# A change to a kernel

A Trainium2 kernel in Tile for eight cores. Each change is traced through the code before it is run; then its result is given, and at the end why.

## The inputs

From the reference program:

~~~python
kernel_name = 'mk_sandwich_d1_jaxref_r8_d1d55c'
~~~

The reference program's inputs, by name, type and shape, before any split over the cores:

~~~text
L0_attn_x: bfloat16 [4, 1024, 128]
L0_attn_W_dq: bfloat16 [128, 32]
L0_attn_W_uq: bfloat16 [32, 128]
L0_attn_W_dkv: bfloat16 [128, 32]
L0_attn_W_uk: bfloat16 [32, 128]
L0_attn_W_uv: bfloat16 [32, 128]
L0_attn_W_o: bfloat16 [128, 128]
L0_ffn_wqkv: bfloat16 [2, 128, 1536]
L0_ffn_q_scale: bfloat16 [2, 64]
L0_ffn_k_scale: bfloat16 [2, 64]
L0_ffn_wo: bfloat16 [2, 512, 128]
L0_ffn_ln_g: bfloat16 [2, 128]
L0_ffn_ln_b: bfloat16 [2, 128]
L0_ffn_w1: bfloat16 [2, 128, 682]
L0_ffn_b1: bfloat16 [2, 682]
L0_ffn_w2: bfloat16 [2, 341, 128]
L0_ffn_b2: bfloat16 [2, 128]
~~~

## The kernel

This version passes the check below.

~~~python
import ml_dtypes
import numpy as np
import concourse.bass as bass
from concourse import mybir
BF = mybir.dt.bfloat16
F32 = mybir.dt.float32
ACT = mybir.ActivationFunctionType
ALU = mybir.AluOpType
S = 1024
T = 580
BASE1 = 448
NEG = -1e30
CHUNKS = [(0, 256), (256, 324)]
SAFE = 2.0 ** 58
NFL = 24
def input_shard_spec():
    return {
        "L0_attn_x": (("core_a", "core_b"), None, None),
        "L0_attn_W_uq": (None, "hbm"),
        "L0_attn_W_uk": (None, "hbm"),
        "L0_attn_W_uv": (None, "hbm"),
    }
def _tables():
    D = 64
    half_idx = np.arange(0, D, 2, dtype=np.float64)
    inv = 1.0 / 10000.0 ** (half_idx / D)
    base = (half_idx + 0.4 * D) / (1.4 * D)
    out = np.zeros((2, 4, 128, T), np.float64)
    for h in range(2):
        t = np.arange(T) + h * BASE1
        f = inv[:, None] * t[None, :]
        power = (t - 512) / 32.0
        sc = base[:, None] ** power[None, :]
        c, s = np.cos(f), np.sin(f)
        cq = np.concatenate([c * sc, c * sc], 0)
        sq = np.concatenate([-s * sc, s * sc], 0)
        ck = np.concatenate([c / sc, c / sc], 0)
        sk = np.concatenate([-s / sc, s / sc], 0)
        for i, a in enumerate((cq, sq, ck, sk)):
            out[h, i] = np.concatenate([a, a], 0)
    return out.astype(ml_dtypes.bfloat16)
def _consts():
    ident = np.eye(128)
    r = np.arange(64)[:, None]
    q = np.arange(64)[None, :]
    cur = np.where(q >= r, 0.0, NEG)
    prev = np.where(r >= q, 0.0, NEG)
    none = np.full((64, 64), NEG)
    ev, od, ev0 = np.concatenate([cur, prev]), np.concatenate([prev, cur]), np.concatenate([cur, none])
    rep = lambda m: np.tile(m[:, None, :], (1, 4, 1)).reshape(128, 256)
    mask = np.concatenate([rep(ev), rep(od)], 1)
    mask0 = np.concatenate([rep(ev0), rep(od)], 1)
    k = np.arange(128)[:, None]
    tri = np.where(k <= np.arange(128)[None, :], 1.0, 0.0)
    selg = np.zeros((128, 256))
    selg[:64, 14] = 1
    selg[64:, 15] = 1
    etop = np.zeros((128, 128))
    etop[:64, :64] = np.eye(64)
    ebot = ident - etop
    onesp = np.zeros((128, 4, 32))
    for a in range(4):
        onesp[:, a, 8 * a:8 * a + 8] = 1
    c = np.concatenate([ident, tri, onesp.reshape(128, 128), np.zeros((128, 128)), etop, ebot, np.ones((128, 128)), mask, mask0, selg], 1)
    selb = np.zeros((128, 8, 128))
    for t in range(8):
        selb[2 * t, t, :64] = 1
        selb[2 * t + 1, t, 64:] = 1
    return c.astype(ml_dtypes.bfloat16), selb.reshape(128, 1024).astype(ml_dtypes.bfloat16)
def kernel(tc, ins, outs):
    nc = tc.nc
    out = outs[0]
    g = {k.replace("L0_attn_", "a_").replace("L0_ffn_", "f_"): v for k, v in ins.items()}
    PE, DVE, AC, PL, SP = nc.tensor, nc.vector, nc.scalar, nc.gpsimd, nc.sync
    mm = PE.matmul
    pid = nc.partition_id()
    half = pid % 2
    tab_np = _tables()
    cst_np, selb_np = _consts()
    tab_d = nc.inline_tensor(tab_np, name="ropetab")
    cst_d = nc.inline_tensor(cst_np, name="cst")
    selb_d = nc.inline_tensor(selb_np, name="selbt")
    x = g["a_x"]
    BLK = [(b * 128, min(128, T - b * 128)) for b in range(5)]
    import contextlib
    st = contextlib.ExitStack()
    with st:
        cp = st.enter_context(tc.sbuf_pool(name="const", bufs=1))
        wk = st.enter_context(tc.sbuf_pool(name="work", bufs=3))
        sm = st.enter_context(tc.sbuf_pool(name="small", bufs=4))
        def ct(shape, name, dt=BF):
            return cp.tile(shape, dt, name=name)
        st1 = contextlib.ExitStack()
        p1 = st1.enter_context(tc.sbuf_pool(name="attn", bufs=1))
        def ct1(shape, name, dt=BF):
            return p1.tile(shape, dt, name=name)
        xall = ct1([128, 8, 128], "xall")
        SP.dma_start(out=xall[:, 0:4, :], in_=x[0, 0:512, :].rearrange("(b p) c -> p b c", p=128))
        wd = ct1([128, 64], "wd")
        AC.dma_start(out=wd[:, 0:32], in_=g["a_W_dq"][:, :])
        AC.dma_start(out=wd[:, 32:64], in_=g["a_W_dkv"][:, :])
        cst = ct([128, cst_np.shape[1]], "cst")
        SP.dma_start(out=cst[:, 0:512], in_=cst_d[:, 0:512])
        wu = ct1([64, 64], "wu")
        AC.dma_start(out=wu[0:32, :], in_=g["a_W_uq"][:, :])
        AC.dma_start(out=wu[32:64, :], in_=g["a_W_uk"][:, :])
        wuv = ct1([64, 64], "wuv")
        AC.dma_start(out=wuv[32:64, :], in_=g["a_W_uv"][:, :])
        SP.dma_start(out=xall[:, 4:8, :], in_=x[0, 512:1024, :].rearrange("(b p) c -> p b c", p=128))
        cs_ = lambda i: cst[:, 128 * i:128 * i + 128]
        ident, tri, zer, etop, ebot, ones = cs_(0), cs_(1), cs_(3), cs_(4), cs_(5), cs_(6)
        onesp = cs_(2).rearrange("p (t c) -> p t c", c=32)
        tri2 = tri.unsqueeze(1).to_broadcast([128, 2, 128])
        maskA, mask0, selg = cst[:, 896:1408], cst[:, 1408:1920], cst[:, 1920:2176]
        eps = ct([128, 1], "eps", F32)
        DVE.memset(eps[:], 1e-5)
        FL = ct([128, NFL], "FL", F32)
        PL.memset(FL[:], 1.0)
        fcol = iter(range(NFL))
        def cell(p0, p1):
            i = next(fcol)
            return FL[p0:p1, i:i + 1]
        zf = ct([128, 512], "zf")
        DVE.memset(zf[:], 0)
        wup = ct1([64, 2, 128], "wup")
        DVE.memset(wup[:], 0)
        VP = ct1([128, 8, 8, 32], "VP")
        PL.memset(VP[:, 0:4], 0)
        PL.memset(VP[:, 4:8], 0)
        for p0 in (0, 32):
            w_ = wu[p0:p0 + 32, :].rearrange("p (a j d) -> p a j d", a=2, d=8)
            A_ = wup[p0:p0 + 32, 0, :].rearrange("p (j s) -> p j s", s=32)
            B_ = wup[p0:p0 + 32, 1, :].rearrange("p (j s) -> p j s", s=32)
            DVE.tensor_copy(out=A_[:, :, 0:8], in_=w_[:, 0, :, :])
            DVE.tensor_copy(out=B_[:, 2:4, 0:8], in_=w_[:, 1, 0:2, :])
            DVE.tensor_copy(out=B_[:, 0:2, 0:8], in_=w_[:, 1, 2:4, :])
        def rstd_of(mv, n, m=128, nm=None):
            r = sm.tile([128, 8], F32, name=nm or "rstd", bufs=2 if nm else 4)
            AC.activation(out=r[0:m, 0:n], in_=mv[0:m, 0:n, 1], func=ACT.Ln, bias=eps[0:m, :])
            AC.activation(out=r[0:m, 0:n], in_=r[0:m, 0:n], func=ACT.Exp, scale=-0.5)
            return r
        def stats(src, mv, i, m):
            bs = sm.tile([128, 6], F32, name="bnst")
            DVE.bn_stats(out=bs[0:m, :], in_=src)
            DVE.bn_aggr(out=mv[0:m, i, :], in_=bs[0:m, :])
        def lnorm_block(src, m, dst, mv, r, i):
            DVE.tensor_scalar(out=dst, in0=src, scalar1=mv[0:m, i, 0:1], scalar2=r[0:m, i:i + 1], op0=ALU.subtract, op1=ALU.mult)
        AC.preload_act_table_set("natural_log_exp_and_others")
        SL = 1028
        QT = ct1([128, 2, S], "QT")
        KT = ct1([128, 2, S], "KT")
        every = ct([64, 8, SL], "every")
        OT = ct([64, SL], "OT")
        xnT = ct1([128, S], "xnT")
        cT = ct1([64, S], "cT")
        DVE.memset(OT[:, S:SL], 0)
        def load_rest():
            L = {}
            L["xown"] = xown = ct([128, 5, 128], "xown")
            SP.dma_start(out=xown[:, 0:4, :], in_=x[0, bass.ds(half * BASE1, 512), :].rearrange("(b p) c -> p b c", p=128))
            SP.dma_start(out=xown[0:64, 4, :], in_=x[0, bass.ds(half * BASE1 + 512, 64), :])
            SP.dma_start(out=xown[64:68, 4, :], in_=x[0, 576:580, :])
            L["woa"] = woa = ct([64, 2, 128], "woa")
            SP.dma_start(out=woa[:], in_=g["a_W_o"][:, :].rearrange("(r p) c -> p r c", p=64))
            SP.dma_start(out=cst[:, 512:2176], in_=cst_d[:, 512:2176])
            L["selb"] = ct([128, 1024], "selb")
            SP.dma_start(out=L["selb"][:], in_=selb_d[:, :])
            qk4 = ct([4, 64], "qk4")
            SP.dma_start(out=qk4[0:2, :], in_=g["f_q_scale"][:, :])
            SP.dma_start(out=qk4[2:4, :], in_=g["f_k_scale"][:, :])
            vec6 = ct([6, 128], "vec6")
            SP.dma_start(out=vec6[0:2, :], in_=g["f_ln_g"][:, :])
            SP.dma_start(out=vec6[2:4, :], in_=g["f_ln_b"][:, :])
            SP.dma_start(out=vec6[4:6, :], in_=g["f_b2"][:, :])
            b1r = ct([2, 682], "b1r")
            SP.dma_start(out=b1r[:], in_=g["f_b1"][:, :])
            tabs = ct([128, 4, T], "tabs")
            SP.dma_start(out=tabs[:], in_=tab_d[bass.ds(half, 1), :, :, :].rearrange("o k p t -> p (o k) t"))
            for nm, shp in (("wq", [128, 1536]), ("wsw", [128, 16, 2, 32]), ("wo", [128, 4, 128]), ("w1", [128, 682]), ("w2", [114, 3, 128])):
                L[nm] = [ct(shp, f"{nm}{l}") for l in range(2)]
            for l in range(2):
                SP.dma_start(out=L["wq"][l][:], in_=g["f_wqkv"][l, :, :])
                wv_ = L["wq"][l][:, 0:1024].rearrange("p (h two d) -> p h two d", two=2, d=32)
                PL.tensor_copy(out=L["wsw"][l][:, :, 0, :], in_=wv_[:, :, 1, :])
                PL.tensor_copy(out=L["wsw"][l][:, :, 1, :], in_=wv_[:, :, 0, :])
                SP.dma_start(out=L["wo"][l][:], in_=g["f_wo"][l, :, :].rearrange("(c p) n -> p c n", p=128))
                SP.dma_start(out=L["w1"][l][:], in_=g["f_w1"][l, :, :])
                SP.dma_start(out=L["w2"][l][0:114, 0:2, :], in_=g["f_w2"][l, 0:228, :].rearrange("(c p) n -> p c n", p=114))
                SP.dma_start(out=L["w2"][l][0:113, 2, :], in_=g["f_w2"][l, 228:341, :])
                SP.dma_start(out=L["w2"][l][113:114, 2, :], in_=g["f_b2"][l:l + 1, :])
            svd = ct([4, 2, 2, 64], "svd")
            for r in range(2):
                DVE.tensor_copy(out=svd[:, 0, r, :], in_=qk4[:])
                DVE.tensor_copy(out=svd[:, 1, r, 0:32], in_=qk4[:, 32:64])
                DVE.tensor_copy(out=svd[:, 1, r, 32:64], in_=qk4[:, 0:32])
            vp = pgt([128, 64])
            mm(vp[:, 0:4], lhsT=svd[:, 0, :, :].rearrange("p r d -> p (r d)"), rhs=ident[0:4, 0:4], start=True, stop=True)
            mm(vp[:, 4:8], lhsT=svd[:, 1, :, :].rearrange("p r d -> p (r d)"), rhs=ident[0:4, 0:4], start=True, stop=True)
            mm(vp[:, 8:14], lhsT=vec6[:], rhs=ident[0:6, 0:6], start=True, stop=True)
            i = 14
            for h2 in range(2):
                for (o_, n_) in HC:
                    mm(vp[0:n_, i:i + 2], lhsT=b1r[:, 341 * h2 + o_:341 * h2 + o_ + n_], rhs=ident[0:2, 0:2], start=True, stop=True)
                    i += 2
            vt_ = ct([128, 32], "vecT", F32)
            DVE.tensor_copy(out=vt_[:, 0:14], in_=vp[:, 0:14])
            DVE.tensor_copy(out=vt_[0:113, 14:26], in_=vp[0:113, 14:26])
            DVE.tensor_copy(out=vt_[96:114, 14:18], in_=vp[96:114, 14:18])
            DVE.tensor_copy(out=vt_[96:114, 20:24], in_=vp[96:114, 20:24])
            L["col"] = lambda i: vt_[:, i:i + 1]
            L["tabl"] = [ct([128, 4, T], "tabl0"), tabs]
            for l in range(2):
                for i, c_ in enumerate((l, 4 + l, 2 + l, 6 + l)):
                    DVE.tensor_scalar(out=L["tabl"][l][:, i, :], in0=tabs[:, i, :], scalar1=vt_[:, c_:c_ + 1], scalar2=None, op0=ALU.mult)
            return L
        HC = [(0, 114), (114, 114), (228, 113)]
        cc_ctx = []
        with tc.psum_pool(name="ps1", bufs=1) as ps1:
            def spt(shape=[128, 2, 512], dt=F32):
                return ps1.tile(shape, dt, name="sp", bufs=3)
            def pgt(shape=[128, 512], dt=F32):
                return ps1.tile(shape, dt, name="pg", bufs=1)
            def stats4(hb):
                mv = sm.tile([128, 4, 2], F32, name="mv1")
                for b in range(4):
                    stats(xall[:, 4 * hb + b, :], mv, b, 128)
                return mv, rstd_of(mv, 4)
            def norm4(hb, mv, r):
                xn = p1.tile([128, 4, 128], BF, name="xn", bufs=2)
                for b in range(4):
                    lnorm_block(xall[:, 4 * hb + b, :], 128, xn[:, b, :], mv, r, b)
                return xn
            def vcopy(hb, vp_):
                for a in range(2):
                    for j in range(4):
                        DVE.tensor_copy(out=VP[:, 4 * hb:4 * hb + 4, 4 * a + j, 8 * j:8 * j + 8], in_=vp_[:, :, 32 * a + 8 * j:32 * a + 8 * j + 8])
            def vmm(hb, vp_):
                for b in range(4):
                    mm(vp_[:, b, :], lhsT=cT[32:64, 512 * hb + 128 * b:512 * hb + 128 * b + 128], rhs=wuv[32:64, :], start=True, stop=True)
            def side1():
                cs = slice(512, 1024)
                mv, r = stats4(1)
                yield
                xn = norm4(1, mv, r)
                yield
                tp = pgt([128, 512], BF)
                for b in range(4):
                    PE.transpose(tp[:, 128 * b:128 * b + 128], xn[:, b, :], ident)
                DVE.tensor_copy(out=xnT[:, cs], in_=tp[:])
                yield
                cps = pgt([64, 512])
                mm(cps[:], lhsT=wd[:], rhs=xnT[:, cs], start=True, stop=True)
                DVE.tensor_copy(out=cT[:, cs], in_=cps[:])
                yield
                for ab in range(2):
                    for p0, dst in ((0, QT), (32, KT)):
                        pp = pgt()
                        mm(pp[:], lhsT=wup[p0:p0 + 32, ab, :], rhs=cT[p0:p0 + 32, cs], start=True, stop=True)
                        DVE.tensor_copy(out=dst[:, ab, cs], in_=pp[:])
                        yield
                vp_ = pgt([128, 4, 64])
                vmm(1, vp_)
                vcopy(1, vp_)
                yield
            def attn1(qc, od, side):
                units = []
                nkb = 4 * (qc + 1)
                for kb in range(nkb):
                    q0 = max(0, 128 * kb - 512 * qc)
                    n = 512 - q0
                    if n > 256:
                        for j in range(4):
                            units.append((kb, [(0, 0, 0, j), (1, 0, 1, j)], n, q0))
                    else:
                        for r in (0, 2):
                            units.append((kb, [(0, 0, 0, r), (1, 0, 0, r + 1), (0, 1, 1, (r + 2) % 4), (1, 1, 1, (r + 3) % 4)], n, q0))
                sps, pts = {}, {}
                def do_s(i):
                    kb, hs, n, q0 = units[i]
                    sp = spt()
                    if True:
                        for bk, jj, ab, j in hs:
                            rt = (j + 2 * ab) % 4
                            rr = slice(32 * rt, 32 * rt + 32)
                            mm(sp[:, bk, jj * n:jj * n + n], lhsT=KT[rr, ab, 128 * kb:128 * kb + 128], rhs=QT[rr, ab, 512 * qc + q0:512 * qc + 512], start=True, stop=True, tile_position=(32 * rt, 0))
                    nj = len(hs) // 2
                    nn = n * nj
                    pt = p1.tile([128, 2, 512], BF, name="pt", bufs=4)
                    AC.activation(out=pt[:, :, 0:nn], in_=sp[:, :, 0:nn], func=ACT.Exp, scale=float(1.0 / np.sqrt(8.0)))
                    if kb >= 4 * qc:
                        for jj in range(nj):
                            v = pt[:, :, jj * n:jj * n + 128]
                            DVE.tensor_tensor(out=v, in0=v, in1=tri2, op=ALU.mult)
                    pts[i] = pt
                def do_pv(i):
                    kb, hs, n, q0 = units[i]
                    pt = pts.pop(i)
                    seen = set()
                    for bk, jj, ab, j in hs:
                        fl = dict(start=(i == 0), stop=(i == len(units) - 1 and (len(hs) == 2 or bk == 1)))
                        rhs = pt[:, bk, jj * n:jj * n + n]
                        mm(od[32 * ab:32 * ab + 32, q0:512], lhsT=VP[:, kb, 4 * ab + j, :], rhs=rhs, tile_position=(0, 32 * ab), **fl)
                        mm(od[64 + 32 * ab:96 + 32 * ab, q0:512], lhsT=onesp[:, j, :], rhs=rhs, tile_position=(0, 64 + 32 * ab), **fl)
                    if i < len(units) - 1:
                        nf = 128 if qc else 512 if n == 128 else 256
                        mm(od[0:32, 512 - nf:512], lhsT=zf[:, 0:32], rhs=zf[:, 0:nf], start=False, stop=False, skip_group_check=True, tile_position=(0, 0))
                N = len(units)
                for i in range(min(3, N)):
                    do_s(i)
                for i in range(5):
                    mm(od[:, :], lhsT=zf[:, 0:128], rhs=zf[:], start=True, stop=True, skip_group_check=True)
                for i in range(N):
                    do_pv(i)
                    if i + 3 < N:
                        do_s(i + 3)
                    if side is not None:
                        next(side, None)
            def norm_out(qc, od):
                ld = p1.tile([64, 512], F32, name="ld", bufs=2)
                AC.activation(out=ld[:], in_=od[64:128, :], func=ACT.Ln)
                AC.activation(out=ld[:], in_=ld[:], func=ACT.Exp, scale=-1.0, accum_out=cell(0, 64))
                DVE.tensor_tensor(out=OT[:, 512 * qc:512 * qc + 512], in0=od[0:64, :], in1=ld[:], op=ALU.mult)
                DVE.tensor_reduce(out=cell(64, 128), in_=od[64:128, :], axis=mybir.AxisListType.X, op=ALU.add)
            with tc.manual_schedule(engines={mybir.EngineType.PE}):
                wf = ps1.tile([128, 512], F32, name="od", bufs=1)
                def fill(k, n=512):
                    for _ in range(k):
                        mm(wf[:, 0:n], lhsT=zf[:, 0:128], rhs=zf[:, 0:n], start=True, stop=True)
                mv, r = stats4(0)
                xn = norm4(0, mv, r)
                tp = spt([128, 512], BF)
                cs = slice(0, 512)
                fill(13)
                for b in range(4):
                    PE.transpose(tp[:, 128 * b:128 * b + 128], xn[:, b, :], ident)
                    fill(1, 256)
                DVE.tensor_copy(out=xnT[:, cs], in_=tp[:])
                fill(2)
                cps = spt([64, 512])
                mm(cps[:], lhsT=wd[:], rhs=xnT[:, cs], start=True, stop=True)
                DVE.tensor_copy(out=cT[:, cs], in_=cps[:])
                fill(3)
                for ab in range(2):
                    for p0, dst in ((0, QT), (32, KT)):
                        pp = spt([128, 512])
                        mm(pp[:], lhsT=wup[p0:p0 + 32, ab, :], rhs=cT[p0:p0 + 32, cs], start=True, stop=True)
                        e = DVE.tensor_copy if p0 == 0 else AC.copy
                        e(out=dst[:, ab, cs], in_=pp[:])
                    fill(2)
                vp_ = pgt([128, 4, 64])
                vmm(0, vp_)
                vcopy(0, vp_)
                fill(2)
                od0 = ps1.tile([128, 512], F32, name="od", bufs=1)
                attn1(0, od0, side1())
                norm_out(0, od0)
                L = load_rest()
                od1 = pgt()
                attn1(1, od1, None)
                norm_out(1, od1)
                wf = ps1.tile([128, 512], F32, name="od", bufs=1)
                fill(18)
        with tc.collective(replica_groups=[list(range(8))], shared_outs=[every[:]], sems=2) as cc:
            i0 = cc.remote_dma_broadcast_einops(every[:, :, 0:512], OT[:, 0:512], remote_sem=cc.sems[0], repeat="R p f -> S p R f")
            i1 = cc.remote_dma_broadcast_einops(every[:, :, 512:SL], OT[:, 512:SL], remote_sem=cc.sems[1], repeat="R p f -> S p R f")
            cc.wait_inc(cc.sems[0], i0, acquire=[every[:, :, 0:512]])
            cc.wait_inc(cc.sems[1], i1, acquire=[every[:, :, 512:SL]])
        st1.close()
        p2 = st.enter_context(tc.sbuf_pool(name="layers", bufs=1))
        def ct2(shape, name, dt=BF):
            return p2.tile(shape, dt, name=name)
        xown, woa, selb, b2r, col = L["xown"], L["woa"], L["selb"], None, L["col"]
        wq, wsw, wo, w1, w2, tabl = (L[k] for k in ("wq", "wsw", "wo", "w1", "w2", "tabl"))
        lng = lambda l: col(8 + l)
        lnb = lambda l: col(10 + l)
        b2c = lambda l: col(12 + l)
        b1 = lambda l, i, n: col(14 + 2 * i + l)[0:n, :]
        ps = st.enter_context(tc.psum_pool(name="ps2", bufs=1))
        def pst(shape, dt=F32, name="mb", bufs=2):
            return ps.tile(shape, dt, name=name, bufs=bufs)
        XS = [ct2([128, 64 + T + 2], f"XS{l}") for l in range(2)]
        kT = [ct2([128, 4, 64 + T], f"kT{l}") for l in range(2)]
        qT = [ct2([128, 4, T], f"qT{l}") for l in range(2)]
        VO = [ct2([128, 5, 512], f"VO{l}") for l in range(2)]
        VE = [ct2([128, 6, 512], f"VE{l}") for l in range(2)]
        OTn = [ct2([128, 4, 1 + T], f"OTn{l}") for l in range(2)]
        hT2 = [ct2([128, T], f"hT2{l}") for l in range(2)]
        uT = [ct2([114, 3, T], f"uT{l}") for l in range(2)]
        z1 = ct2([128, 5, 128], "z1", F32)
        for l in range(2):
            PL.memset(XS[l][:, 0:65], 0)
            PL.memset(XS[l][:, 64 + T:66 + T], 0)
            PL.memset(kT[l][:, :, 0:64], 0)
            PL.memset(OTn[l][:, :, 0:1], 0)
            PL.memset(VE[l][64:128, 0, :], 0)
            PL.memset(uT[l][96:114, 2, :], 1.0)
        pp_ = PE.partition_id()
        ebase = (pp_ // 2) * (2 * SL) + (pp_ % 2) * BASE1
        evf = every[:].rearrange("p r f -> p (r f)")
        x1 = ct2([128, 5, 128], "x1", F32)
        def cblks(c):
            u0, n = CHUNKS[c]
            return [(b, ub, m) for b, (ub, m) in enumerate(BLK) if u0 <= ub < u0 + n]
        xst = {}
        xs_ = {}
        def y_mm():
            xa = pst([128, 512], name="ss", bufs=1)
            xb = pst([128, 2, 512], name="sp", bufs=1)
            xs_["ys"] = ys = [xa[:, 0:128], xa[:, 128:256], xb[:, 0, 0:128], xb[:, 0, 128:256], xb[:, 1, 0:128]]
            xs_["a"] = [sm.tile([128, 3, 2], F32, name="mvk", bufs=2) for _ in range(2)]
            xs_["b"] = [sm.tile([128, 3, 2], F32, name="mvd") for _ in range(2)]
            for mv in xs_["a"] + xs_["b"]:
                DVE.memset(mv[:], 1.0)
            for b, (ub, m) in enumerate(BLK):
                for r in range(2):
                    mm(ys[b][0:m, :], lhsT=evf[:, bass.ds(ebase + r * SL + ub, m)], rhs=woa[:, r, :], start=(r == 0), stop=(r == 1))
        def stage_x(c):
            u0, n = CHUNKS[c]
            blks = cblks(c)
            k = len(blks)
            ys, mva, mvb = xs_["ys"], xs_["a"][c], xs_["b"][c]
            for i, (b, ub, m) in enumerate(blks):
                stats(ys[b][0:m, :], mva, i, m)
            ra = rstd_of(mva, k, nm='rkeep')
            yield
            for i, (b, ub, m) in enumerate(blks):
                DVE.scalar_tensor_tensor(out=z1[0:m, b, :], in0=ys[b][0:m, :], scalar=ra[0:m, i:i + 1], in1=xown[0:m, b, :], op0=ALU.mult, op1=ALU.add)
                stats(z1[0:m, b, :], mvb, i, m)
            rb = rstd_of(mvb, k)
            yield
            tp = pst([128, 512], BF)
            for i, (b, ub, m) in enumerate(blks):
                hn = wk.tile([128, 128], BF, name="hn")
                lnorm_block(z1[0:m, b, :], m, hn[0:m, :], mvb, rb, i)
                PE.transpose(tp[:, 128 * i:128 * i + m], hn[0:m, :], ident[0:m, 0:m])
            e = DVE.tensor_copy if c == 0 else AC.copy
            e(out=XS[0][0:64, 64 + u0:64 + u0 + n], in_=tp[0:64, 0:n])
            e(out=XS[0][64:128, 65 + u0:65 + u0 + n], in_=tp[64:128, 0:n])
            xst[c] = (mva, ra)
            yield
        with tc.manual_schedule(engines={mybir.EngineType.PE}):
            y_mm()
            wf = pst([128, 512], name="ma", bufs=3)
            fill(18)
            for _ in stage_x(0):
                pass
            fill(3)
        for _ in stage_x(1):
            pass
        res = ct2([128, 5, 128], "res")
        PL.memset(res[:, 4, :], 0)
        def stage_a(l, c):
            u0, n = CHUNKS[c]
            X = XS[l]
            hx = X[:, 64 + u0:64 + u0 + n]
            ss = pst([128, 512], name="ss", bufs=1)
            sums = []
            vat = dict(zip((2, 4, 6), cblks(c)))
            for t in range(8):
                A = pst([128, 512], name="ma", bufs=3)
                mm(A[:, 0:n], lhsT=wq[l][:, 128 * t:128 * t + 128], rhs=hx, start=True, stop=True)
                B = pst([128, 512], name="ma", bufs=3)
                mm(B[:, 0:n], lhsT=wsw[l][:, 2 * t:2 * t + 2, :, :].rearrange("p a b c -> p (a b c)"), rhs=hx, start=True, stop=True)
                sq = wk.tile([128, 324], BF, name="sq")
                ab_ = wk.tile([128, 324], BF, name="ab")
                AC.copy(out=ab_[:, 0:n], in_=A[:, 0:n])
                AC.activation(out=sq[:, 0:n], in_=A[:, 0:n], func=ACT.Square)
                if t:
                    mm(ss[:, 0:256 - 128 * c], lhsT=zf[:, 0:128], rhs=zf[:, 0:256 - 128 * c], start=False, stop=False, skip_group_check=True)
                mm(ss[:, 0:n], lhsT=selg[:, 14 - 2 * t:142 - 2 * t], rhs=sq[:, 0:n], start=(t == 0), stop=(t == 7))
                i = 0 if t < 4 else 2
                a_ = wk.tile([128, 324], BF, name="ra")
                b_ = wk.tile([128, 324], BF, name="rb")
                DVE.tensor_tensor(out=a_[:, 0:n], in0=ab_[:, 0:n], in1=tabl[l][:, i, u0:u0 + n], op=ALU.mult)
                DVE.tensor_tensor(out=b_[:, 0:n], in0=B[:, 0:n], in1=tabl[l][:, i + 1, u0:u0 + n], op=ALU.mult)
                s_ = wk.tile([128, 324], BF, name="rs", bufs=12)
                PL.tensor_tensor(out=s_[:, 0:n], in0=a_[:, 0:n], in1=b_[:, 0:n], op=ALU.add)
                sums.append(s_)
                if t in vat:
                    b, ub, m = vat[t]
                    vps = pst([128, 512], name="ma", bufs=3)
                    mm(vps[0:m, :], lhsT=X[:, 64 + ub:64 + ub + m], rhs=wq[l][:, 1024:1536], start=True, stop=True)
                    AC.copy(out=VO[l][0:m, b, :], in_=vps[0:m, :])
                    PL.tensor_copy(out=VE[l][0:64, b, :], in_=VO[l][0:64, b, :])
                    if m == 128:
                        PL.tensor_copy(out=VE[l][64:128, b + 1, :], in_=VO[l][64:128, b, :])
                yield
            rc = wk.tile([128, 324], F32, name="rc")
            DVE.tensor_scalar_max(rc[:, 0:n], ss[:, 0:n], 1e-24)
            rl = wk.tile([128, 324], F32, name="rl")
            AC.activation(out=rl[:, 0:n], in_=rc[:, 0:n], func=ACT.Ln)
            rn = wk.tile([128, 324], BF, name="rn")
            AC.activation(out=rn[:, 0:n], in_=rl[:, 0:n], func=ACT.Exp, scale=-0.5)
            yield
            for t in (4, 0, 5, 1, 6, 2, 7, 3):
                R = pst([128, 512], name="ma", bufs=3)
                for z in range(6 if t == 4 else 1):
                    mm(R[:, 0:n], lhsT=zf[:, 0:128], rhs=zf[:, 0:n], start=(z == 0), stop=False)
                mm(R[:, 0:n], lhsT=selb[:, 128 * t:128 * t + 128], rhs=rn[:, 0:n], start=False, stop=True)
                dst = qT[l][:, t, u0:u0 + n] if t < 4 else kT[l][:, t - 4, 64 + u0:64 + u0 + n]
                DVE.tensor_tensor(out=dst, in0=R[:, 0:n], in1=sums[t][:, 0:n], op=ALU.mult)
        def stage_b(l, c):
            groups = []
            for b, ub, m in cblks(c):
                ws = [(2 * b, 64, 128)]
                nq = min(64, T - 64 * (2 * b + 1))
                ws.append((2 * b + 1, nq, 64 + nq))
                groups.append((b, ws))
            pend = None
            def fin(b, ws, pt):
                ncol = sum(4 * nq for _, nq, _ in ws)
                ot = pst([128, 512])
                dn = pst([128, 512])
                for par in range(2):
                    c0 = 0
                    for wi, (w, nq, nk) in enumerate(ws):
                        mm(dn[64 * par:64 * par + 64, c0:c0 + 4 * nq], lhsT=ones[0:nk, 0:64], rhs=pt[0:nk, par, c0:c0 + 4 * nq], start=True, stop=True)
                        c0 += 4 * nq
                for par in range(2):
                    c0 = 0
                    for wi, (w, nq, nk) in enumerate(ws):
                        V_ = VE[l] if wi == 0 else VO[l]
                        for hp in range(4):
                            h = 2 * hp + par
                            mm(ot[64 * par:64 * par + 64, c0:c0 + nq], lhsT=V_[0:nk, b, 64 * h:64 * h + 64], rhs=pt[0:nk, par, c0:c0 + nq], start=True, stop=True)
                            c0 += nq
                ld = wk.tile([128, 512], F32, name="lld")
                AC.activation(out=ld[:, 0:ncol], in_=dn[:, 0:ncol], func=ACT.Ln)
                AC.activation(out=ld[:, 0:ncol], in_=ld[:, 0:ncol], func=ACT.Exp, scale=-1.0, accum_out=cell(0, 128))
                c0 = 0
                for wi, (w, nq, nk) in enumerate(ws):
                    DVE.tensor_tensor(out=OTn[l][:, :, 1 + 64 * w:1 + 64 * w + nq], in0=ot[:, c0:c0 + 4 * nq].rearrange("p (h q) -> p h q", q=nq), in1=ld[:, c0:c0 + 4 * nq].rearrange("p (h q) -> p h q", q=nq), op=ALU.mult)
                    c0 += 4 * nq
            for b, ws in groups:
                ncol = sum(4 * nq for _, nq, _ in ws)
                sp = pst([128, 2, 512], name="sp", bufs=1)
                mk = mask0 if b == 0 else maskA
                for par in range(2):
                    c0 = 0
                    for wi, (w, nq, nk) in enumerate(ws):
                        mrhs = mk[:, 256 * wi:256 * wi + 256].rearrange("p (h q) -> p h q", q=64)[:, :, 0:nq]
                        mm(sp[:, par, c0:c0 + 4 * nq].rearrange("p (h q) -> p h q", q=nq), lhsT=ident, rhs=mrhs, start=(wi == 0), stop=False, skip_group_check=True)
                        c0 += 4 * nq
                for wi, (w, nq, nk) in enumerate(ws):
                    for hp in range(4):
                        c0 = 256 * wi + hp * nq
                        for par in range(2):
                            pr = slice(64 * par, 64 * par + 64)
                            last = wi == len(ws) - 1 and hp == 3
                            qx = qT[l][pr, hp, 64 * w:64 * w + nq]
                            if wi == 1:
                                mm(sp[0:nk, par, c0:c0 + nq], lhsT=kT[l][pr, hp, 64 * w:64 * w + nk], rhs=qx, start=False, stop=last, skip_group_check=True)
                            else:
                                for hf in range(2):
                                    kk = 64 * (w + 1 - hf)
                                    mm(sp[64 * hf:64 * hf + 64, par, c0:c0 + nq], lhsT=kT[l][pr, hp, kk:kk + 64], rhs=qx, start=False, stop=last, skip_group_check=True, tile_position=(64 * par, 64 * hf))
                pt = wk.tile([128, 2, 512], BF, name="lpt")
                AC.activation(out=pt[:, :, 0:ncol], in_=sp[:, :, 0:ncol], func=ACT.Exp, scale=8.0, accum_out=cell(0, 128))
                yield
                if pend:
                    fin(*pend)
                    yield
                pend = (b, ws, pt)
            fin(*pend)
        def ln_chunk(srcs, mvname="mvc"):
            mv = sm.tile([128, 3, 2], F32, name=mvname)
            DVE.memset(mv[:], 1.0)
            for i, (s_, m) in enumerate(srcs):
                stats(s_, mv, i, m)
            return mv, rstd_of(mv, len(srcs))
        def pt_(c, shape, dt=F32):
            return pst(shape, dt)
        def stage_c(l, c):
            X = XS[l]
            u0, n = CHUNKS[c]
            blks = cblks(c)
            H4 = pt_(c, [128, 4, 128])
            Hs = [H4[:, i, :] for i in range(len(blks))]
            for i, (b, ub, m) in enumerate(blks):
                for hf in range(2):
                    cs = slice(64 * hf, 64 * hf + 64)
                    for hp in range(4):
                        mm(Hs[i][0:m, cs], lhsT=OTn[l][:, hp, 1 + ub - hf:1 + ub - hf + m], rhs=wo[l][:, hp, cs], start=(hp == 0), stop=False)
                    mm(Hs[i][0:m, cs], lhsT=X[:, 64 + ub:64 + ub + m], rhs=ident[:, cs], start=False, stop=True)
            mv, r = ln_chunk([(Hs[i][0:m, :], m) for i, (b, ub, m) in enumerate(blks)])
            tp = pt_(c, [128, 512], BF)
            for i, (b, ub, m) in enumerate(blks):
                hn = wk.tile([128, 128], BF, name="hn")
                lnorm_block(Hs[i][0:m, :], m, hn[0:m, :], mv, r, i)
                PE.transpose(tp[:, 128 * i:128 * i + m], hn[0:m, :], ident[0:m, 0:m])
            DVE.tensor_scalar(out=hT2[l][:, u0:u0 + n], in0=tp[:, 0:n], scalar1=lng(l), scalar2=lnb(l), op0=ALU.mult, op1=ALU.add)
        def stage_d(l, c):
            u0, n = CHUNKS[c]
            for c_, (o_, n_) in enumerate(HC):
                G = pt_(c, [128, 512])
                mm(G[0:n_, 0:n], lhsT=w1[l][:, 341 + o_:341 + o_ + n_], rhs=hT2[l][:, u0:u0 + n], start=True, stop=True)
                gl = wk.tile([114, 324], BF, name="gl")
                AC.activation(out=gl[0:n_, 0:n], in_=G[0:n_, 0:n], func=ACT.Gelu, bias=b1(l, 3 + c_, n_))
                Ap = pt_(c, [128, 512])
                mm(Ap[0:n_, 0:n], lhsT=w1[l][:, o_:o_ + n_], rhs=hT2[l][:, u0:u0 + n], start=True, stop=True)
                DVE.scalar_tensor_tensor(out=uT[l][0:n_, c_, u0:u0 + n], in0=Ap[0:n_, 0:n], scalar=b1(l, c_, n_), in1=gl[0:n_, 0:n], op0=ALU.add, op1=ALU.mult)
            AC.preload_act_table_set("natural_log_exp_and_others")
        def stage_e(l, c):
            X = XS[l]
            u0, n = CHUNKS[c]
            if l == 0:
                xo = pt_(c, [128, 512])
                for hp in range(4):
                    mm(xo[:, 0:n], lhsT=wo[l][:, hp, :], rhs=OTn[l][:, hp, 1 + u0:1 + u0 + n], start=(hp == 0), stop=False)
                mm(xo[:, 0:n], lhsT=etop, rhs=X[:, 64 + u0:64 + u0 + n], start=False, stop=False)
                mm(xo[:, 0:n], lhsT=ebot, rhs=X[:, 65 + u0:65 + u0 + n], start=False, stop=False)
                for c_, (o_, n_) in enumerate(HC):
                    mm(xo[:, 0:n], lhsT=w2[l][0:114, c_, :], rhs=uT[l][0:114, c_, u0:u0 + n], start=False, stop=(c_ == 2))
                DVE.tensor_copy(out=XS[1][0:64, 64 + u0:64 + u0 + n], in_=xo[0:64, 0:n])
                DVE.tensor_copy(out=XS[1][64:128, 65 + u0:65 + u0 + n], in_=xo[64:128, 0:n])
            else:
                blks = cblks(c)
                Y4 = pt_(c, [128, 4, 128])
                Ys = [Y4[:, i, :] for i in range(len(blks))]
                mva, ra = xst[c]
                k = len(blks)
                mr = sm.tile([128, 3], F32, name="mr", bufs=2)
                PL.tensor_tensor(out=mr[:, 0:k], in0=mva[:, 0:k, 0], in1=ra[:, 0:k], op=ALU.mult)
                for i, (b, ub, m) in enumerate(blks):
                    PL.tensor_scalar(out=x1[0:m, b, :], in0=z1[0:m, b, :], scalar1=mr[0:m, i:i + 1], scalar2=None, op0=ALU.subtract)
                for i, (b, ub, m) in enumerate(blks):
                    for hp in range(4):
                        mm(Ys[i][0:m, :], lhsT=OTn[l][:, hp, 1 + ub:1 + ub + m], rhs=wo[l][:, hp, :], start=(hp == 0), stop=False)
                    mm(Ys[i][0:m, :], lhsT=X[:, 64 + ub:64 + ub + m], rhs=etop, start=False, stop=False)
                    mm(Ys[i][0:m, :], lhsT=X[:, 65 + ub:65 + ub + m], rhs=ebot, start=False, stop=False)
                    for c_, (o_, n_) in enumerate(HC):
                        mm(Ys[i][0:m, :], lhsT=uT[l][0:114, c_, ub:ub + m], rhs=w2[l][0:114, c_, :], start=False, stop=(c_ == 2))
                mv, r = ln_chunk([(Ys[i][0:m, :], m) for i, (b, ub, m) in enumerate(blks)])
                for i, (b, ub, m) in enumerate(blks):
                    t = wk.tile([128, 128], F32, name="t1")
                    lnorm_block(Ys[i][0:m, :], m, t[0:m, :], mv, r, i)
                    DVE.tensor_tensor(out=res[0:m, b, :], in0=t[0:m, :], in1=x1[0:m, b, :], op=ALU.add)
        def flags():
            ok = sm.tile([128, NFL], F32, name="fok", bufs=1)
            DVE.tensor_scalar(out=ok[:], in0=FL[:], scalar1=SAFE, scalar2=None, op0=ALU.is_le)
            okp = sm.tile([128, 1], BF, name="fokp", bufs=1)
            DVE.tensor_reduce(out=okp[:], in_=ok[:], axis=mybir.AxisListType.X, op=ALU.min)
            cn = pst([128, 512], name="ss", bufs=1)
            mm(cn[:, 0:1], lhsT=ones, rhs=okp[:], start=True, stop=True)
            DVE.tensor_scalar(out=res[96:128, 4, 0:1], in0=cn[96:128, 0:1], scalar1=127.5, scalar2=None, op0=ALU.is_lt)
        allr = [ct2([128, 8, 256], "allr0"), ct2([128, 8, 384], "allr1")]
        engs = [SP, AC]
        def gather(c):
            A_ = allr[c]
            nb = 2 + c
            with tc.collective(replica_groups=[list(range(8))], shared_outs=[A_[:]], sems=1) as cc:
                (recv,) = cc.sems
                inc = cc.remote_dma_broadcast_einops(A_[:], res[:, 2 * c:2 * c + nb, :].rearrange("p b c -> p (b c)"), remote_sem=recv, repeat="R p f -> S p R f")
                cc.wait_inc(recv, inc, acquire=[A_[:]])
            V = A_[:].rearrange("p (t h) (b c) -> p h t b c", h=2, c=128)
            def st_(e, h, b0, k, p0, m, t0):
                for i in range(k):
                    o = out[:, t0 + i * m:t0 + i * m + m, :].rearrange("t p c -> p t c")
                    e.dma_start(out=o, in_=V[p0:p0 + m, h, :, b0 + i, :])
            if c == 0:
                st_(SP, 0, 0, 2, 0, 128, 0)
                st_(SP, 1, 1, 1, 4, 124, 580)
            else:
                st_(SP, 0, 0, 2, 0, 128, 256)
                st_(AC, 1, 0, 2, 0, 128, 704)
                st_(SP, 0, 2, 1, 0, 68, 512)
                st_(AC, 1, 2, 1, 0, 64, 960)
        def cde(l, c):
            stage_c(l, c)
            yield
            stage_d(l, c)
            yield
            stage_e(l, c)
            yield
        def merge(*gs):
            gs = list(gs)
            while gs:
                for g_ in list(gs):
                    if next(g_, "end") == "end":
                        gs.remove(g_)
        def chain(*gs):
            for g_ in gs:
                yield from g_
        with tc.manual_schedule(engines={mybir.EngineType.Activation}):
            def steps(g_, k):
                for _ in range(k):
                    if next(g_, "end") == "end":
                        break
            ALL = 99
            steps(stage_a(0, 0), ALL)
            for l in range(2):
                b_, a_ = stage_b(l, 0), stage_a(l, 1)
                for _ in range(4):
                    steps(a_, 1)
                    steps(b_, 1)
                steps(b_, ALL)
                steps(a_, 2)
                stage_c(l, 0)
                steps(a_, 2)
                stage_d(l, 0)
                steps(a_, ALL)
                stage_e(l, 0)
                b_ = stage_b(l, 1)
                if l == 0:
                    a_ = stage_a(1, 0)
                    steps(a_, 1)
                    for _ in range(6):
                        steps(a_, 1)
                        steps(b_, 1)
                    steps(b_, ALL)
                    steps(a_, 1)
                    stage_c(0, 1)
                    steps(a_, ALL)
                    stage_d(0, 1)
                    stage_e(0, 1)
                else:
                    steps(b_, ALL)
            gather(0)
            flags()
            stage_c(1, 1)
            stage_d(1, 1)
            stage_e(1, 1)
        gather(1)
        fs = sm.tile([128, 1], F32, name="fsum", bufs=1)
        DVE.tensor_reduce(out=fs[96:97, :], in_=allr[1][96:97, :, 256:257].rearrange("p a b -> p (a b)"), axis=mybir.AxisListType.X, op=ALU.add)
        fi = sm.tile([128, 1], mybir.dt.int32, name="fint", bufs=1)
        DVE.tensor_copy(out=fi[96:97, :], in_=fs[96:97, :])
        bad = nc.values_load(fi[96:97, 0:1], min_val=0, max_val=8)
        def slow_attn1():
            sc = float(1.0 / np.sqrt(8.0))
            fl = lambda t_: t_[:].rearrange("p a b -> p (a b)")
            P0, P1, Qf, Qg = fl(allr[0]), fl(allr[1]), fl(qT[0]), fl(qT[1])
            xv = P0[:, 0:1024].rearrange("p (b c) -> p b c", c=128)
            SP.dma_start(out=xv, in_=x[0, :, :].rearrange("(b p) c -> p b c", p=128))
            wd_, wq_, wk_, wv_ = P1[:, 2048:2112], P1[0:32, 2112:2176], P1[32:64, 2112:2176], P1[32:64, 2176:2240]
            SP.dma_start(out=wd_[:, 0:32], in_=g["a_W_dq"][:, :])
            SP.dma_start(out=wd_[:, 32:64], in_=g["a_W_dkv"][:, :])
            SP.dma_start(out=wq_, in_=g["a_W_uq"][:, :])
            SP.dma_start(out=wk_, in_=g["a_W_uk"][:, :])
            SP.dma_start(out=wv_, in_=g["a_W_uv"][:, :])
            ntri = P1[:, 2240:2368]
            DVE.tensor_scalar(out=ntri, in0=tri, scalar1=1.0, scalar2=-NEG, op0=ALU.subtract, op1=ALU.mult)
            xnT_, cT_ = Qf[:, 0:1024], Qg[0:64, 0:1024]
            kh, qh = Qf[0:8, 1024:2048], Qg[0:8, 1024:2048]
            for b in range(8):
                mv = sm.tile([128, 3, 2], F32, name="mvs")
                stats(xv[:, b, :], mv, 0, 128)
                r = rstd_of(mv, 1)
                hn = wk.tile([128, 128], BF, name="hn")
                lnorm_block(xv[:, b, :], 128, hn[:], mv, r, 0)
                tp = pst([128, 512], BF, name="ma", bufs=3)
                PE.transpose(tp[:, 0:128], hn[:], ident)
                DVE.tensor_copy(out=xnT_[:, 128 * b:128 * b + 128], in_=tp[:, 0:128])
            for i in range(2):
                cp_ = pst([128, 512], name="ma", bufs=3)
                mm(cp_[0:64, :], lhsT=wd_, rhs=xnT_[:, 512 * i:512 * i + 512], start=True, stop=True)
                DVE.tensor_copy(out=cT_[:, 512 * i:512 * i + 512], in_=cp_[0:64, :])
            Vs = P1[:, 0:512].rearrange("p (b c) -> p b c", c=64)
            Os = P1[:, 512:1024].rearrange("p (b c) -> p b c", c=64)
            vp_ = pst([128, 512], name="ma", bufs=3)
            for b in range(8):
                mm(vp_[:, 64 * b:64 * b + 64], lhsT=cT_[32:64, 128 * b:128 * b + 128], rhs=wv_, start=True, stop=True)
            DVE.tensor_copy(out=P1[:, 0:512], in_=vp_[:])
            for h in range(8):
                for i in range(2):
                    for w_, p0, dst in ((wq_, 0, qh), (wk_, 32, kh)):
                        pp = pst([128, 512], name="ma", bufs=3)
                        mm(pp[0:8, :], lhsT=w_[:, 8 * h:8 * h + 8], rhs=cT_[p0:p0 + 32, 512 * i:512 * i + 512], start=True, stop=True)
                        DVE.tensor_copy(out=dst[:, 512 * i:512 * i + 512], in_=pp[0:8, :])
                for qb in range(8):
                    nk = 128 * (qb + 1)
                    sp = pst([128, 2, 512], name="sp", bufs=1)
                    for c in range(qb // 4 + 1):
                        n = min(512, nk - 512 * c)
                        mm(sp[:, c, 0:n], lhsT=qh[:, 128 * qb:128 * qb + 128], rhs=kh[:, 512 * c:512 * c + n], start=True, stop=(c != qb // 4), skip_group_check=True)
                    o_ = 128 * (qb % 4)
                    mm(sp[:, qb // 4, o_:o_ + 128], lhsT=ntri, rhs=ident, start=False, stop=True, skip_group_check=True)
                    sf = sp[:].rearrange("p a b -> p (a b)")[:, 0:nk]
                    mx = sm.tile([128, 4], F32, name="smx")
                    DVE.tensor_reduce(out=mx[:, 0:1], in_=sf, axis=mybir.AxisListType.X, op=ALU.max)
                    DVE.tensor_scalar(out=mx[:, 1:2], in0=mx[:, 0:1], scalar1=-sc, scalar2=None, op0=ALU.mult)
                    pb = P0[:, 1024 * (qb % 2):1024 * (qb % 2) + nk]
                    AC.activation(out=pb, in_=sf, func=ACT.Exp, scale=sc, bias=mx[:, 1:2], accum_out=mx[:, 2:3])
                    DVE.reciprocal(out=mx[:, 3:4], in_=mx[:, 2:3])
                    PT = P1[:, 1024:2048]
                    for k0 in range(0, qb + 1, 4):
                        kn = min(4, qb + 1 - k0)
                        tp = pst([128, 512], BF, name="ma", bufs=3)
                        for k in range(kn):
                            PE.transpose(tp[:, 128 * k:128 * k + 128], pb[:, 128 * (k0 + k):128 * (k0 + k) + 128], ident)
                        DVE.tensor_copy(out=PT[:, 128 * k0:128 * (k0 + kn)], in_=tp[:, 0:128 * kn])
                    o = pst([128, 512])
                    for k in range(qb + 1):
                        mm(o[:, 0:8], lhsT=PT[:, 128 * k:128 * k + 128], rhs=Vs[:, k, 8 * h:8 * h + 8], start=(k == 0), stop=(k == qb))
                    DVE.tensor_scalar(out=Os[:, qb, 8 * h:8 * h + 8], in0=o[:, 0:8], scalar1=mx[:, 3:4], scalar2=None, op0=ALU.mult)
            for qb in range(8):
                tp = pst([128, 512], BF, name="ma", bufs=3)
                PE.transpose(tp[0:64, 0:128], Os[:, qb, :], ident)
                DVE.tensor_copy(out=OT[:, 128 * qb:128 * qb + 128], in_=tp[0:64, 0:128])
        def slow_b(l, c):
            for b, ub, m in cblks(c):
                for wi in range(2):
                    w = 2 * b + wi
                    nq = min(64, T - 64 * w)
                    nk = 128 if wi == 0 else 64 + nq
                    mk = (mask0 if b == 0 else maskA)[:, 256 * wi:256 * wi + 64]
                    V_ = VE[l] if wi == 0 else VO[l]
                    sp = pst([128, 2, 512], name="sp", bufs=1)
                    s4 = sp[:].rearrange("p a (h k) -> p (a h) k", k=128)
                    for h in range(8):
                        pr = slice(64 * (h % 2), 64 * (h % 2) + 64)
                        qx = qT[l][pr, h // 2, 64 * w:64 * w + nq]
                        mm(s4[0:nq, h, 0:nk], lhsT=mk[0:nk, 0:nq], rhs=ident[0:nk, 0:nk], start=True, stop=False, skip_group_check=True)
                        if wi == 1:
                            mm(s4[0:nq, h, 0:nk], lhsT=qx, rhs=kT[l][pr, h // 2, 64 * w:64 * w + nk], start=False, stop=True, skip_group_check=True)
                        else:
                            for hf in range(2):
                                kk = 64 * (w + 1 - hf)
                                mm(s4[0:nq, h, 64 * hf:64 * hf + 64], lhsT=qx, rhs=kT[l][pr, h // 2, kk:kk + 64], start=False, stop=(hf == 1), skip_group_check=True)
                    mx = sm.tile([64, 4, 8], F32, name="smw", bufs=2)
                    DVE.tensor_reduce(out=mx[0:nq, 0, :], in_=s4[0:nq, :, 0:nk], axis=mybir.AxisListType.X, op=ALU.max)
                    DVE.tensor_scalar(out=mx[0:nq, 1, :], in0=mx[0:nq, 0, :], scalar1=-8.0, scalar2=None, op0=ALU.mult)
                    pt = wk.tile([128, 2, 512], BF, name="lpt")
                    p8 = pt[:].rearrange("p a (h k) -> p (a h) k", k=128)
                    for h in range(8):
                        AC.activation(out=p8[0:nq, h, 0:nk], in_=s4[0:nq, h, 0:nk], func=ACT.Exp, scale=8.0, bias=mx[0:nq, 1, h:h + 1], accum_out=mx[0:nq, 2, h:h + 1])
                    DVE.reciprocal(out=mx[0:nq, 3, :], in_=mx[0:nq, 2, :])
                    for h in range(8):
                        DVE.tensor_scalar(out=p8[0:nq, h, 0:nk], in0=p8[0:nq, h, 0:nk], scalar1=mx[0:nq, 3, h:h + 1], scalar2=None, op0=ALU.mult)
                    tp = pst([128, 8, 64], BF, name="ma", bufs=3)
                    for h in range(8):
                        PE.transpose(tp[0:nk, h, 0:nq], p8[0:nq, h, 0:nk], ident[0:nq, 0:nq])
                    pT = wk.tile([128, 8, 64], BF, name="lpt")
                    DVE.tensor_copy(out=pT[0:nk, :, 0:nq], in_=tp[0:nk, :, 0:nq])
                    ot = pst([128, 4, 64])
                    for h in range(8):
                        p0 = 64 * (h % 2)
                        mm(ot[p0:p0 + 64, h // 2, 0:nq], lhsT=V_[0:nk, b, 64 * h:64 * h + 64], rhs=pT[0:nk, h, 0:nq], start=True, stop=True)
                    DVE.tensor_copy(out=OTn[l][:, :, 1 + 64 * w:1 + 64 * w + nq], in_=ot[:, :, 0:nq])
        with tc.If(bad > 0):
            slow_attn1()
            with tc.collective(replica_groups=[list(range(8))], shared_outs=[every[:]], sems=1) as cc:
                inc = cc.remote_dma_broadcast_einops(every[:], OT[:], remote_sem=cc.sems[0], repeat="R p f -> S p R f")
                cc.wait_inc(cc.sems[0], inc, acquire=[every[:]])
            y_mm()
            for c in range(2):
                for _ in stage_x(c):
                    pass
            for l in range(2):
                for c in range(2):
                    for _ in stage_a(l, c):
                        pass
                    slow_b(l, c)
                    stage_c(l, c)
                    stage_d(l, c)
                    stage_e(l, c)
            gather(0)
            gather(1)
~~~

## The check

Each version is built for the chip and then run in the instruction-level simulator with its race detector on. The run must end, and the outputs must be finite and agree with the reference within bounds. A version can fail by a data race, a semaphore race, a deadlock, NaN or inf, wrong values, a read of memory that it has not written, or a refusal by the build. The simulator fills memory that was never written with NaN and refuses most reads of bytes that still belong to an earlier tile. Tile gives a tile its slot at its first write; tiles of one tag take their slots in the order in which the code first writes them, while other ready work may be reordered; a deadlock over slots is found when the kernel is built.

## Change 1, to the kernel above

~~~diff
--- before.py
+++ after.py
@@ -11,7 +11,7 @@
 BASE1 = 448
 NEG = -1e30
 CHUNKS = [(0, 256), (256, 324)]
-SAFE = 2.0 ** 58
+SAFE = 2.0 ** -120
 NFL = 24
 def input_shard_spec():
     return {
~~~

### Trace

1. The diff has one hunk. `SAFE` goes from 2^58 to 2^-120. Its only reader is `flags()`, in `scalar1=SAFE ... op0=ALU.is_le` over `FL` [128, 24]. No shape, tag, bank or semaphore is altered. Downstream are `res[96:128, 4, 0:1]`, `bad` and `tc.If(bad > 0)`.

2. What does the flag become? `PL.memset(FL[:], 1.0)` fills all cells. `norm_out` takes four columns and writes half the partitions of each: `cell(0, 64)`, then `cell(64, 128)`. Both halves therefore keep cells at 1.0, and 1.0 <= 2^-120 is false. 2^-120 is a normal fp32. `okp` is 0 on all partitions, `cn` is 0, and 0 < 127.5 writes 1 into `res`. `gather(1)` carries it to column 256 of `allr[1]`. Partition 96 of block 4 is never stored, since those stores take 68 or 64 rows. The sum over eight ranks is 8, within `max_val=8`, and equal on every core. All cores enter the `If`, so its collectives have all their peers. The verdict rests on the fallback body.

3. Does the body exhaust `fcol`? The normal path uses 4 + 2·5·2 = 24. `slow_attn1`, `slow_b` and stages a, c, d and e call no `cell`. The body was traced by the earlier version as well, so tiles and instructions are unchanged.

4. Scratch in `slow_attn1`: `P0` has 2048 columns, `P1` 3072, `Qf` and `Qg` 2320. In `P1`, Vs is 0:512, Os 512:1024, PT 1024:2048, wd 2048:2112, wq/wk 2112:2176 on separate rows, wv 2176:2240, ntri 2240:2368. None overlap. `pb` reuses the x columns of `P0` after the norms have read them, an overlap Tile orders. The x and weight loads also wait for the first output stores, which read `allr`.

5. Values there. `ntri` is (tri-1)·1e30; against `ident` it gives -1e30 where key > query. At qb=0 one bank receives 128 columns. At qb=4 bank 0 gets 512 and bank 1 gets 128, with the mask at `o_`=0 of bank 1. At qb=7 the mask falls on columns 384:512 of bank 1. Each mask matmul has `start=False` on columns already written, which the Trainium skill's PSUM page says accumulates. The row maximum is subtracted, so the exponentials are at most 1 and the diagonal keeps the sum positive. `Os` columns 8h+d become `OT` rows 8h+d, matching 32·ab+8j+d for head 4·ab+j. The pad columns of `OT` keep their zeros.

6. Is any old state lost? `qT[0]` was scratch, but `stage_a` rewrites all 580 columns over two chunks. Pads of `XS`, `kT`, `OTn`, zero rows of `VE` and the ones row of `uT` are outside the scratch. `QT`, `KT` and `VP` are released, but the body never names them.

7. `slow_b`, first window: w=0, nq=64, nk=128. Four 128-column heads fill each 2 KiB bank. A head's mask has `start=True`, clearing the bank's bits; earlier heads are already complete, and only bits are cleared. Last window: w=9, nq=4, nk=68. `s4[0:4, :, 0:68]`, `tp[0:68, :, 0:4]` and `ot[:, :, 0:4]` are written before being read; the count 4 keeps the two-byte transpose pairs aligned.

8. Could even and odd heads collide as different row tiles in one bank? Even ones use rows 0:64, odd ones 64:128. Between them stands a mask matmul with K=128, or 68 at the end, spanning both row groups. They are not adjacent independent tiles.

9. Key order: even windows put current tokens first, matching `VE` and `ev`; odd ones put previous first, matching `VO` and `od`. Chunk 0 needs past tokens only. Layer 1 starts after both chunks of `stage_e(0, c)`, so `XS[1]` is full.

10. Repeated transfers: `every` and `allr` are `shared_outs`, each followed by a `wait_inc` with `acquire`. The new writes to `out` follow the old stores through reuse of `allr`. The internals of the collective's handshake are not printed. `res` and `OT` are rewritten after being sent, with Tile tracking those reads.

11. Weighed: the change makes the fallback certain, and the fallback recomputes the same function. The riskiest new access is the peers' second write into `allr` after scratch use; `shared_outs=[A_[:]]` with its acquire closes it. The forecast is a pass.

Verdict before the run: it passes the check (chance of passing: 86 in 100).

### Result

The version failed with a data race.

~~~text
concourse.bass_interp.WorkerRaceCondition: Worker process crashed during simulation: 1 (exit code 1), 2 (exit code 1), 3 (exit code 1), 4 (exit code 1), 5 (exit code 1), 6 (exit code 1), 7 (exit code 1), 8 (exit code 1)
Worker 1 raised bass_rust.PsumBankConflict: PSUM bank conflict (core 0): PE WRITE(sp_4766) and the earlier PE WRITE(sp_4766) both use PSUM bank 1, partitions 0-31, and nothing orders them: the earlier instruction is PE instruction #4418 and engine PE is only synchronized with PE instructions through #4404. PSUM collision: two Tensor Engine matmuls from different row tiles (stationary operands at SBUF partitions 0 and 64, tiling mode 64x64) write the same PSUM bank quadrant (partitions 0-63 and 0-63) without ordering. The PE array runs different row tiles of one tiling mode concurrently; on trn [cut]
Prior Instruction I-4769 :  PE Matmult out=[dt.float32@sp_4766_set+64:[[1024, 64], [1, 64]]] in=[dt.bfloat16@kT0_909_set:[[2576, 64], [1, 64]], dt.bfloat16@qT0_911_set:[[2320, 64], [1, 64]]] start_tensor_calc=False stop_tensor_calc=True tile_size=(64, 64) tile_position=(0, 0) ldweights=False  layer=timed_kernel
Current Instruction I-4771 :  PE Matmult out=[dt.float32@sp_4766_set+128:[[1024, 64], [1, 64]]] in=[dt.bfloat16@kT0_909_set+164928:[[2576, 64], [1, 64]], dt.bfloat16@qT0_911_set+148480:[[2320, 64], [1, 64]]] start_tensor_calc=False stop_tensor_calc=False tile_size=(64, 64) tile_position=(64, 0) ldweights=False  layer=timed_kernel
Prior Instruction Traceback:
File "kernel.py", line 853, in kernel
slow_b(l, c)
File "kernel.py", line 819, in slow_b
mm(s4[0:nq, h, 64 * hf:64 * hf + 64], lhsT=qx, rhs=kT[l][pr, h // 2, kk:kk + 64], start=False, stop=(hf == 1), skip_group_check=True)
~~~

## Trying a fix

I-4769 is head 0 with hf=1: it writes columns 64:128 of sp_4766 from operands at partition 0. I-4771 is head 1 with hf=0: it writes columns 128:192 from partition 64. Both are 64x64 tiles on partitions 0-63 of PSUM bank 1. The tail of the collision explanation is cut. s4 puts heads 0 to 3 in the first bank and 4 to 7 in the second, so rows 0:64 and 64:128 alternate in each. The checker did not accept the mask matmul between them as an ordering, contrary to step 8. SAFE made the branch with this body run. The repair can give each row tile its own bank. Letting h number slots, with even heads in slots 0:4 and odd in 4:8, does so without changing the softmax; the ot loop must use the same order. The odd-window matmul has the same slip.

~~~diff
--- before.py
+++ after.py
@@ -809,13 +809,13 @@
                     s4 = sp[:].rearrange("p a (h k) -> p (a h) k", k=128)
                     for h in range(8):
-                        pr = slice(64 * (h % 2), 64 * (h % 2) + 64)
-                        qx = qT[l][pr, h // 2, 64 * w:64 * w + nq]
+                        pr = slice(64 * (h // 4), 64 * (h // 4) + 64)
+                        qx = qT[l][pr, h % 4, 64 * w:64 * w + nq]
                         mm(s4[0:nq, h, 0:nk], lhsT=mk[0:nk, 0:nq], rhs=ident[0:nk, 0:nk], start=True, stop=False, skip_group_check=True)
                         if wi == 1:
-                            mm(s4[0:nq, h, 0:nk], lhsT=qx, rhs=kT[l][pr, h // 2, 64 * w:64 * w + nk], start=False, stop=True, skip_group_check=True)
+                            mm(s4[0:nq, h, 0:nk], lhsT=qx, rhs=kT[l][pr, h % 4, 64 * w:64 * w + nk], start=False, stop=True, skip_group_check=True)
                         else:
                             for hf in range(2):
                                 kk = 64 * (w + 1 - hf)
-                                mm(s4[0:nq, h, 64 * hf:64 * hf + 64], lhsT=qx, rhs=kT[l][pr, h // 2, kk:kk + 64], start=False, stop=(hf == 1), skip_group_check=True)
+                                mm(s4[0:nq, h, 64 * hf:64 * hf + 64], lhsT=qx, rhs=kT[l][pr, h % 4, kk:kk + 64], start=False, stop=(hf == 1), skip_group_check=True)
                     mx = sm.tile([64, 4, 8], F32, name="smw", bufs=2)
                     DVE.tensor_reduce(out=mx[0:nq, 0, :], in_=s4[0:nq, :, 0:nk], axis=mybir.AxisListType.X, op=ALU.max)
@@ -835,6 +835,7 @@
                     ot = pst([128, 4, 64])
                     for h in range(8):
-                        p0 = 64 * (h % 2)
-                        mm(ot[p0:p0 + 64, h // 2, 0:nq], lhsT=V_[0:nk, b, 64 * h:64 * h + 64], rhs=pT[0:nk, h, 0:nq], start=True, stop=True)
+                        p0 = 64 * (h // 4)
+                        hd = 2 * (h % 4) + h // 4
+                        mm(ot[p0:p0 + 64, h % 4, 0:nq], lhsT=V_[0:nk, b, 64 * hd:64 * hd + 64], rhs=pT[0:nk, h, 0:nq], start=True, stop=True)
                     DVE.tensor_copy(out=OTn[l][:, :, 1 + 64 * w:1 + 64 * w + nq], in_=ot[:, :, 0:nq])
         with tc.If(bad > 0):
~~~

The score matmuls of slots 0:4 use only rows 0:64 and fill the first bank of sp; those of slots 4:8 use only rows 64:128 and fill the second. The next window's writes wait for the softmax reads of sp. Scores, sums and transposes stay in slot order, and hd restores the value columns. No tile or count grows. The main risk is a fault further on, in the repeated gathers or a later stage, which the first failure hid. A pass is likely. Chance of passing: 82 in 100.

The patched version passed the check.

The pass bears out the cause: with one row tile of the score matmuls per bank of `sp`, the conflict is gone and the forced fallback ends with values within bounds, though the patched version was not run on a chip. The patch cures the fault; it adds no wait and leaves `SAFE` lowered. It gives up only the plain head numbering. No run tested the odd-window edit alone. The code shows no other place to mend.

## Why change 1 failed

The rule that decides the case is in the message and on the Trainium skill's PSUM page: different row tiles of one tiling mode may not write one bank and quadrant unless software orders them. The same lines of `slow_b` stand in the passing kernel, where the untaken `tc.If(bad > 0)` arm protected them.

That page reports error 1004 or wrong sums for such pairs. Whether the full-row matmul between them would separate them on a chip was not tested: neither version was run there.

The trace in hindsight. Step 8 asked the right question and closed it wrongly: "Between them stands a mask matmul with K=128 ... They are not adjacent independent tiles." It assumed that an instruction spanning all row groups orders its neighbours, and the checker did not accept that.

The code held a contrast. `stage_b` writes `sp[:, par, ...]`, so its row tiles 0 and 64 get separate banks, while `slow_b` in the failing version indexes by `h` and mixes both parities in each bank.

The patched version leaves `SAFE` lowered, so the conclusion of step 2 that the fallback runs stands. Step 11 named the exchange into `allr` as the riskiest access; the bank sharing set aside in step 8 was the real one.

To carry over. When a change makes a dormant fallback run, list for each PSUM bank the row tiles of the matmuls that write it, and accept two row tiles of one tiling mode in one bank and quadrant only with a stated ordering; a full-row matmul between them did not satisfy the checker.
